# A change to a kernel

A Trainium2 kernel in Tile. Each change is traced through the code before it is run; then its result is given, and at the end why.

## The inputs

From the reference program:

~~~python
kernel_name = 'mk_conv_seq_d1_conv_nchw384_a830e4'
def setup_inputs(seed: int = 0):
    np.random.seed(seed)
    _w = jnp.asarray
    def _rec_inputs():
        import jax
        import jax.numpy as jnp
        _gk = jax.random.key(seed)
        x = -0.0005058 + 1 * jax.random.normal(jax.random.fold_in(_gk, 1), (4, 384, 48, 48), jnp.float32)
        return x
    x = _rec_inputs()
    def _L0_conv_setup():
        import jax, jax.numpy as jnp
        import numpy as np
        from jax import lax
        DIM = 384
        NUM_HEADS = 8
        HEAD_DIM = DIM // NUM_HEADS
        KS = 7
        LN_EPS = 1e-06
        BN_EPS = 1e-05
        def _layernorm(t, g, b):
            mu = jnp.mean(t, axis=-1, keepdims=True)
            var = jnp.mean(jnp.square(t - mu), axis=-1, keepdims=True)
            return (t - mu) * lax.rsqrt(var + LN_EPS) * g + b
        key = jax.random.key(seed)
        ks = jax.random.split(key, 8)
        B, C, H, W = (4, DIM, 48, 48)
        x = jax.random.normal(ks[0], (B, C, H, W), dtype=jnp.float32)
        conv_w = jax.random.normal(ks[1], (C, 1, KS, KS), dtype=jnp.float32) * (1.0 / KS)
        bn_gamma = jnp.ones((C,), jnp.float32)
        bn_beta = jnp.zeros((C,), jnp.float32)
        bn_mean = jnp.zeros((C,), jnp.float32)
        bn_var = jnp.ones((C,), jnp.float32)
        ln_gamma = jnp.ones((C,), jnp.float32)
        ln_beta = jnp.zeros((C,), jnp.float32)
        qkv_w = jax.random.normal(ks[2], (3 * C, C), dtype=jnp.float32) * C ** (-0.5)
        qkv_b = jnp.zeros((3 * C,), jnp.float32)
        proj_w = jax.random.normal(ks[3], (C, C), dtype=jnp.float32) * C ** (-0.5)
        proj_b = jnp.zeros((C,), jnp.float32)
        return dict(x=x, conv_w=conv_w, bn_gamma=bn_gamma, bn_beta=bn_beta, bn_mean=bn_mean, bn_var=bn_var, ln_gamma=ln_gamma, ln_beta=ln_beta, qkv_w=qkv_w, qkv_b=qkv_b, proj_w=proj_w, proj_b=proj_b)
    _L0_conv_all = _L0_conv_setup()
    _L0_conv_in = {k: v for k, v in _L0_conv_all.items() if k in ('conv_w', 'bn_gamma', 'bn_beta', 'bn_mean', 'bn_var', 'ln_gamma', 'ln_beta', 'qkv_w', 'qkv_b', 'proj_w', 'proj_b', )}
    del _L0_conv_all
    return {
        "x": x,
        "L0_conv_conv_w": _L0_conv_in["conv_w"],
        "L0_conv_bn_gamma": _L0_conv_in["bn_gamma"],
        "L0_conv_bn_beta": _L0_conv_in["bn_beta"],
        "L0_conv_bn_mean": _L0_conv_in["bn_mean"],
        "L0_conv_bn_var": _L0_conv_in["bn_var"],
        "L0_conv_ln_gamma": _L0_conv_in["ln_gamma"],
        "L0_conv_ln_beta": _L0_conv_in["ln_beta"],
        "L0_conv_qkv_w": _L0_conv_in["qkv_w"],
        "L0_conv_qkv_b": _L0_conv_in["qkv_b"],
        "L0_conv_proj_w": _L0_conv_in["proj_w"],
        "L0_conv_proj_b": _L0_conv_in["proj_b"],
    }
~~~

## The kernel

This version passes the check below. Parts that the changes do not touch are left out, as marked.

~~~python
from collections import deque
from contextlib import ExitStack
from itertools import chain, cycle
import concourse.bass as bass
import concourse.tile as tile
from concourse import mybir
from concourse.masks import make_identity
from concourse._compat import with_exitstack
F32 = mybir.dt.float32
AF = mybir.ActivationFunctionType
ALU = mybir.AluOpType
AX = mybir.AxisListType
P = 128
NH = 8
HD = 48
KS = 7
LN_EPS = 1e-6
BN_EPS = 1e-5
SAFE = 1e15
RG = 8
BATCH = 6
NSLOT = 12
X_SLOTS = 4, 7
# ... lines 24 to 29 stand in the diff
    tails = a[288:384].rearrange("(h c r) f -> h r c f", h=2, c=3)
    return [(0, heads[0]), (48, tails[0]), (64, heads[1]), (112, tails[1])]
@with_exitstack
def unshifted_pass(
    ctx: ExitStack,
    tc: tile.TileContext,
    x: bass.AP,
    conv_w: bass.AP,
    bn: bass.AP,
# ... lines 39 to 46 left out
    inside: bass.AP,
    judge,
):
    nc = tc.nc
    B, C, N = x.shape
    W = 48
    H = N // W
    CC = C // P
    G = RG * W
    NG = N // G
    NB = G // P
    NP = NH // 2
    KB = N // P
    SCALE = float(HD) ** -0.5
    HA = HD + 1
    NT = B * NG
    PAD = KS // 2
    const = ctx.enter_context(tc.tile_pool(name="const", bufs=1))
    big = ctx.enter_context(tc.tile_pool(name="big", bufs=1))
    work = ctx.enter_context(tc.tile_pool(name="work", bufs=2))
    dram = ctx.enter_context(tc.tile_pool(name="dram", bufs=2, space=bass.MemoryType.DRAM))
    ps_r = ctx.enter_context(tc.tile_pool(name="ps_r", bufs=2, space=bass.MemoryType.PSUM))
    ps_o = ctx.enter_context(tc.tile_pool(name="ps_o", bufs=2, space=bass.MemoryType.PSUM))
# ... lines 70 to 76 left out
    def two_banks():
        return next(either)()
    def over_chunks(a):
        return a.rearrange("p (o g) -> p o g", o=1).to_broadcast([P, CC, G])
    def load_packed(dst, src, queue=nc.sync, tails=None):
        for p0, piece in segments(src):
            by = tails if tails and p0 % 64 else queue
            by.dma_start(out=dst[p0 : p0 + piece.shape[0]], in_=piece)
    xn = {}
    def load_x(b, g):
        t = big.tile([P, CC, G], F32, tag=f"xn{g}", name=f"xn{b}_{g}")
        load_packed(t, x[b, :, g * G : (g + 1) * G])
        xn[b, g] = t
    slabs = {}
    def load_slab(b, g, tails=None):
        first, end = max(0, g * RG - PAD), min(H, (g + 1) * RG + PAD)
        t = work.tile([P, CC, (RG + 2 * PAD) * W], F32, tag="slab", name=f"slab{b}_{g}")
        load_packed(t[:, :, 0 : (end - first) * W], x[b, :, first * W : end * W], tails=tails)
        slabs[b, g] = (t, first, end)
# ... lines 96 to 101 left out
    natural = const.tile([P, CC, T0 + 3], F32, tag="natural", name="natural")
    norms = const.tile([P, 6, CC], F32, tag="norms", name="norms")
    vec = const.tile([P, CC, T0 + 3], F32, tag="vec", name="vec")
    cw, shift, gain, beta = vec[:, :, 0:T0], vec[:, :, T0], vec[:, :, T0 + 1], vec[:, :, T0 + 2]
    inv = const.tile([P, CC], F32, tag="inv", name="inv")
    neg_half = const.tile([P, CC], F32, tag="neg_half", name="neg_half")
    qk_vec = const.tile([P, 2, CC], F32, tag="qk_vec", name="qk_vec")
    vbp = const.tile([P, CC, 1], F32, tag="vbp", name="vbp")
    pb = const.tile([P, CC], F32, tag="pb", name="pb")
    ident = const.tile([P, P], F32, tag="ident", name="ident")
    mean_w = const.tile([P, P], F32, tag="mean_w", name="mean_w")
    eps = const.tile([P, 1], F32, tag="eps", name="eps")
    nc.gpsimd.memset(neg_half, -0.5)
# ... lines 115 to 120 stand in the diff
    nc.scalar.dma_start(out=taps_in, in_=conv_w)
    load_slab(0, 0)
    load_x(0, 0)
    nc.gpsimd.tensor_scalar_add(inv, norms[:, 3], BN_EPS)
    nc.gpsimd.tensor_tensor(inv, inv, neg_half, ALU.pow)
    nc.vector.tensor_copy(natural[:, :, T0 + 1 :], norms[:, 4:6].rearrange("p v c -> p c v"))
    nc.vector.tensor_mul(inv, inv, norms[:, 0])
    nc.vector.tensor_mul(natural[:, :, T0], norms[:, 2], inv)
    nc.vector.tensor_sub(natural[:, :, T0], norms[:, 1], natural[:, :, T0])
    for c in range(CC):
        nc.vector.tensor_scalar(
            natural[:, c, 0:T0], taps_in[:, c], inv[:, c : c + 1], None, ALU.mult
        )
    queues = cycle((nc.gpsimd, nc.scalar, nc.gpsimd))
    for c in range(CC):
        for r, n, first in ((0, HD, 0), (64, HD, 1), (48, 16, 6), (112, 16, 7)):
            head = first + 2 * c if first < 6 else first
            ch = head * HD + (16 * c if first >= 6 else 0)
            while n:
                part = min(n, P - ch % P)
                next(queues).dma_start(
                    out=vec[r : r + part, c, :],
                    in_=natural[ch % P : ch % P + part, ch // P, :],
                )
                r, n, ch = r + part, n - part, ch + part
    w_qk = const.tile([P, CC, 2, CC, P], F32, tag="w_qk", name="w_qk")
    w_v = const.tile([P, CC, C], F32, tag="w_v", name="w_v")
    w_o = const.tile([P, CC, C], F32, tag="w_o", name="w_o")
    diagonals = [
        work.tile([P, 2, C], F32, tag="pt", name="pt", bufs=5) for _ in range(-(-PE_TAPS // 6))
    ]
    staged = [
        big.tile([P, CC, C], F32, tag=f"k{NG - 1 - i}", name=f"staged{i}") for i in range(2)
    ]
    load_packed(w_v, qkv_wT[:, 2 * C :])
    load_packed(staged[1], qkv_wT[:, C : 2 * C])
    load_packed(staged[0], qkv_wT[:, 0:C])
    load_x(0, 1)
    for g in range(2, NG):
        load_x(0, g)
    with nc.allow_non_contiguous_dma(reason="a few vectors, once"):
        for j in range(2):
            r = 64 * j
            nc.gpsimd.dma_start(out=qk_vec[r : r + HD], in_=qk_b[j, :, :, 0:CC])
            for c in range(CC):
                nc.gpsimd.dma_start(
                    out=qk_vec[r + HD : r + 64, :, c], in_=qk_b[j, 16 * c : 16 * c + 16, :, CC]
                )
        load_packed(vbp, v_b.rearrange("o c -> c o"), nc.gpsimd)
    nc.gpsimd.dma_start(out=pb, in_=proj_b)
    load_packed(w_o, proj_wT)
    loads.close()
    taps = sorted(range(KS * KS), key=lambda t: (abs(t // KS - PAD), abs(t % KS - PAD)))
    accs = {}
    def window(slab, a, g, first, end, c, tap):
        dy, dx = tap // KS - PAD, tap % KS - PAD
        r0, r1 = max(g * RG, -dy), min((g + 1) * RG, H - dy)
        c0, c1 = max(0, -dx), min(W, W - dx)
        if r0 >= r1:
            return None
        img = slab[:, c, : (end - first) * W].rearrange("p (h w) -> p h w", w=W)
        a = a.rearrange("p (h w) -> p h w", w=W)
        return (
            img[:, r0 + dy - first : r1 + dy - first, c0 + dx : c1 + dx],
            a[:, r0 - g * RG : r1 - g * RG, c0:c1],
        )
    def conv_ops(t):
        b, g = divmod(t, NG)
        if t + 1 < NT:
            load_slab(*divmod(t + 1, NG))
        slab, first, end = slabs[b, g]
        acc = work.tile([P, CC, G], F32, tag="acc", name=f"acc{t}", bufs=3)
# ... lines 193 to 212 stand in the diff
        for i, tap in enumerate(taps[:PE_TAPS]):
            nc.scalar.mul(diagonal(i), ident, cw[:, 0, tap : tap + 1])
    first_sum = accumulator()[:, 0, :G]
    coming_products = deque(enumerate(taps[:PE_TAPS]))
    def first_products(n):
        slab, first, end = slabs[0, 0]
        for _ in range(n):
            i, tap = coming_products.popleft()
            src, part = window(slab, first_sum, 0, first, end, 0, tap)
            nc.tensor.matmul(
                part, lhsT=diagonal(i), rhs=src, start=i == 0, stop=i == PE_TAPS - 1
            )
    def norm_slots(t):
        return (6, 9) if t else (8, 10)
    def spare(t, s, half):
# ... lines 228 to 234 stand in the diff
        if g:
            time -= {(2, 0): 0.7, (4, 1): 1.4}.get((s, half), 0.0)
        if t == 0:
            time -= {(7, 1): 1.1, (8, 1): 1.4, (9, 1): 1.1, (11, 0): 5.0}.get((s, half), 0.0)
        elif t + 1 < NT:
            time -= {(5, 1): 2.3, (6, 1): 2.2, (7, 1): 2.3, (9, 0): 0.4, (10, 0): 4.5}.get(
# ... lines 241 to 258 stand in the diff
    due = [
        (points.index(("slot", t - 1, norm_slots(t - 1)[0], 0)), t * each) for t in range(1, NT)
    ]
    share = {}
    def plan(done):
        done = float(done)
        given = round(done)
        for i, point in enumerate(points):
            ahead = [(sum(room[i:end]), n - done) for end, n in due if end > i]
            rate = max((n / time for time, n in ahead[: 2 * NG]), default=0.0)
            done += rate * room[i]
            share[point] = round(done) - given
            given = round(done)
    def convolve(*point):
        for _ in range(share[point]):
            next(stream)
    few = G // 32
    def spread(s):
        return s.rearrange("p (k i) -> p k i", i=1).to_broadcast([P, few, 32])
    class Norm:
        def __init__(self, src):
            self.src = src
            self.buf = work.tile([P, CC, G], F32, tag="sq", name="sq")
        def squares(self):
            nc.scalar.activation(self.buf, self.src, AF.Square)
        def square_jobs(self):
            for c in range(CC):
                yield lambda c=c: nc.scalar.activation(
                    self.buf[:, c, :], self.src[:, c, :], AF.Square
                )
        def add(self, src):
            nc.vector.tensor_add(self.buf[:, 0, :], src[:, 0, :], src[:, 1, :])
            nc.vector.tensor_add(self.buf[:, 0, :], self.buf[:, 0, :], src[:, 2, :])
        def sum(self):
            self.add(self.src)
        def sum_squares(self):
            self.add(self.buf)
        def mean(self):
            self.m = two_banks()[:, 0, :G]
            nc.tensor.matmul(self.m, lhsT=mean_w, rhs=self.buf[:, 0, :], start=True, stop=True)
        def mean_kept(self):
# ... lines 300 to 302 left out
            nc.scalar.copy(self.m, m)
        def mean_of(self, src):
            self.m = two_banks()[:, 0, :G]
            project(self.m, lambda c: mean_w, lambda c: src[:, c, :])
        def centre(self):
            nc.vector.tensor_sub(self.src, self.src, over_chunks(self.m))
        def root(self):
            y, u = self.buf[:, 1, :], self.buf[:, 2, :]
            nc.scalar.activation(u, self.m, AF.Ln, bias=eps)
            nc.scalar.activation(y, u, AF.Exp, scale=-0.5)
            nc.scalar.activation(u, y, AF.Square)
        def newton(self):
            y, u = self.buf[:, 1, :], self.buf[:, 2, :]
            nc.vector.scalar_tensor_tensor(u, self.m, eps, u, ALU.add, ALU.mult)
            nc.vector.scalar_tensor_tensor(u, u, -1.0, y, ALU.add, ALU.mult)
            nc.vector.scalar_tensor_tensor(y, u, -0.5, y, ALU.mult, ALU.add)
            return over_chunks(y)
        def out(self):
            part = work.tile([P, few], F32, tag="part", name="part")
            parts = dram.tile([32, 4, few], F32, tag="parts", name="parts")
            self.four = work.tile([P, 4 * few], F32, tag="four", name="four")
            nc.vector.transpose(self.buf[:, 1, :], self.buf[:, 0, :])
            nc.vector.tensor_reduce(
                part, self.buf[:, 1, :].rearrange("p (k i) -> p k i", i=32), AX.X, ALU.add
            )
            nc.sync.dma_start(out=parts.rearrange("i q k -> q i k"), in_=part)
            nc.sync.dma_start(
# ... lines 330 to 332 left out
                .to_broadcast([4, 32, 4 * few]),
            )
        def few_in(self):
            self.v = work.tile([P, few], F32, tag="few", name="few")
            nc.vector.tensor_reduce(
                self.v, self.four.rearrange("p (q k) -> p k q", k=few), AX.X, ALU.add
            )
        def few_centre(self):
# ... lines 341 to 343 left out
            nc.vector.scalar_tensor_tensor(
                self.src, over_chunks(m), -1.0 / C, self.src, ALU.mult, ALU.add
            )
        def few_variance(self):
            self.few_in()
            nc.vector.tensor_scalar(self.v, self.v, 1.0 / C, LN_EPS, ALU.mult, ALU.add)
        def few_root(self):
            self.y = work.tile([P, few], F32, tag="few_y", name="few_y")
            self.u = work.tile([P, few], F32, tag="few_u", name="few_u")
            nc.scalar.activation(self.u, self.v, AF.Ln)
            nc.scalar.activation(self.y, self.u, AF.Exp, scale=-0.5)
            nc.scalar.activation(self.u, self.y, AF.Square)
        def few_newton(self):
            u, y = self.u, self.y
            nc.vector.tensor_mul(u, u, self.v)
            nc.vector.scalar_tensor_tensor(u, u, -1.0, y, ALU.add, ALU.mult)
            nc.vector.scalar_tensor_tensor(y, u, -0.5, y, ALU.mult, ALU.add)
            nc.vector.transpose(self.buf[:, 2, :], spread(y))
            return over_chunks(self.buf[:, 2, :])
        def scale(self, rs):
            nc.vector.tensor_mul(self.src, self.src, rs)
    def project(dst, weights, src, n=G):
        for c in range(CC):
            nc.tensor.matmul(dst, lhsT=weights(c), rhs=src(c), start=c == 0, stop=c == CC - 1)
    def gather_tails(dst, src):
        for c in range(CC):
            for r in (0, 64):
                nc.sync.dma_start(
                    out=dst[r + 16 * c : r + 16 * c + 16], in_=src[r + HD : r + 64, c, :]
                )
    keys, values = {}, {}
    def from_x(b, g, before=None, ao=None):
        src = xn[b, g]
# ... lines 377 to 384 left out
        def value(blk, r):
            project(
                r[:, :C],
                lambda c: src[:, c, blk * P : (blk + 1) * P],
                lambda c: w_v[:, c, :],
            )
            yield
            nc.scalar.copy(v[:, blk, :, 0:HD], r[:, :C].rearrange("p (h d) -> p h d", d=HD))
            yield
        def key(u, r):
            project(r[:, :G], lambda c: w_qk[:, c, 1, u, :], lambda c: src[:, c, :])
            yield
            nc.scalar.activation(
                k[:, u, :], r[:, :G], AF.Identity, bias=qkb[:, 1, u : u + 1]
# ... lines 399 to 401 left out
            yield
        def query(u, r):
            project(r[:, :G], lambda c: w_qk[:, c, 0, u, :], lambda c: src[:, c, :])
            queries_of_group.append(r)
            yield
            if u == CC - 1:
                for i, q in enumerate(queries_of_group):
                    nc.scalar.activation(
                        src[:, i, :], q[:, :G], AF.Identity, bias=qkb[:, 0, i : i + 1]
                    )
            yield
        def output(co, r):
            project(r[:, :G], lambda c: w_o[:, c, co * P : (co + 1) * P], lambda c: ao[:, c, :])
            yield
            finish(before, co, r[:, :G])
            yield
        todo = [(value, i) for i in range(NB)] + [(key, i) for i in range(CC)]
        todo += [(query, i) for i in range(CC)]
        if ao is not None:
            todo += [(output, i) for i in range(CC)]
        while todo:
            r = two_banks()
            steps = [f(i, r[:, j, :]) for j, (f, i) in enumerate(todo[:2])]
            todo = todo[2:]
            for step in steps + steps:
# ... lines 427 to 456 stand in the diff
    def scale_rows(i, c):
        heads = staged[i][:, c, 0:288].rearrange("p (u h d) -> p u h d", h=2, d=HD)
        tails = staged[i][:, c, 288:384].rearrange("p (h u r) -> p h u r", h=2, r=16)
        for h in range(2):
# ... lines 461 to 471 stand in the diff
        for co in range(CC):
            project(
                m[:, co : co + 1],
                lambda c: w_o[:, c, co * P : (co + 1) * P],
                lambda c: vbp[:, c, :],
            )
        added = const.tile([P, CC], F32, tag="inv", name="added")
        nc.scalar.copy(added, m)
        nc.vector.tensor_add(pb, pb, added)
    queries = {}
    def local_end(t, rs):
        acc = accs[t]
        nc.vector.tensor_mul(acc, acc, rs)
    def query_end(t):
        acc = accs.pop(t)
        q = xn[divmod(t, NG)]
        q3 = work.tile([P, G], F32, tag="qt", name=f"qt{t}")
        queries[t] = q, q3
        for c in range(CC):
            nc.vector.scalar_tensor_tensor(
                q[:, c, :], acc[:, c, :], gain[:, c : c + 1], q[:, c, :], ALU.mult, ALU.add
            )
        gather_tails(q3, q)
    outputs = {}
    ended = []
    def pair_out():
        if not ended:
            return
        t, p, sums = ended[0]
        if p == 0:
            ao = work.tile([P, CC, G], F32, tag="ao", name=f"ao{t}")
            ao3 = work.tile([P, G], F32, tag="aot", name=f"aot{t}", bufs=1)
            den = dram.tile([NH, G], F32, tag="den", name=f"den{t}")
            outputs[t] = ao, ao3, den
        ao, ao3, den = outputs[t]
        dst = ao[:, p, :] if p < CC else ao3
        nc.scalar.copy(dst[0 : 64 + HA], sums[0 : 64 + HA, 0, :G])
    def pair_add():
        if not ended:
            return
        t, p, sums = ended.pop()
        ao, ao3, den = outputs[t]
        dst = (ao[:, p, :] if p < CC else ao3)[0 : 64 + HA]
        nc.vector.tensor_add(dst, sums[0 : 64 + HA, 1, :G], dst)
        for j in range(2):
            r = 64 * j
            nc.sync.dma_start(out=den[2 * p + j : 2 * p + j + 1], in_=dst[r + HD : r + HA])
        if p == NP - 1:
            for c in range(CC):
                for r in (0, 64):
                    nc.sync.dma_start(
                        out=ao[r + HD : r + 64, c, :], in_=ao3[r + 16 * c : r + 16 * c + 16]
                    )
    def divide(t):
        few = NH * G // P
        rd = work.tile([P, few], F32, tag="rd", name="rd")
        rb = work.tile([P, CC, G], F32, tag="rb", name="rb", bufs=1)
        rden = dram.tile([NH, G], F32, tag="rden", name=f"rden{t}")
        nc.sync.dma_start(out=rd, in_=outputs[t][2].rearrange("h (k f) -> (h k) f", f=few))
        nc.vector.reciprocal(rd, rd)
        for bound, op in ((SAFE, ALU.is_le), (1 / SAFE, ALU.is_ge)):
            nc.vector.scalar_tensor_tensor(inside, rd, bound, inside, op, ALU.mult)
        nc.sync.dma_start(out=rden.rearrange("h (k f) -> (h k) f", f=few), in_=rd)
        heads = rden[0:6].rearrange("(c h) n -> h c n", h=2)
        for j in range(2):
            r = 64 * j
            last = rden[6 + j : 7 + j].rearrange("o (x n) -> o x n", x=1)
            nc.sync.dma_start(
                out=rb[r : r + HD], in_=heads[j : j + 1].to_broadcast([HD, CC, G])
            )
            nc.sync.dma_start(out=rb[r + HD : r + 64], in_=last.to_broadcast([16, CC, G]))
        return rb
    residuals = {}
    def load_residual(t):
        b, g = divmod(t, NG)
        xr = work.tile([P, CC, G], F32, tag="xr", name=f"xr{t}")
        nc.sync.dma_start(
            out=xr, in_=x[b, :, g * G : (g + 1) * G].rearrange("(c p) n -> p c n", p=P)
        )
        residuals[t] = xr
    held = {}
    def hold(t):
        held[t] = dram.tile([P, CC, G], F32, tag=f"held{t % NG}", name=f"held{t}", bufs=1)
        nc.sync.dma_start(out=held[t], in_=outputs[t][0])
    def fetch(t):
# ... lines 557 to 569 stand in the diff
    jobs = deque()
    weighing = deque()
    sums = None
    def score(t, p, kb):
        q, q3 = queries[t]
        k, k3 = keys[t // NG, kb // NB]
        blk = kb % NB
        r = ring()
        for j in range(2):
            rows = slice(64 * j, 64 * j + HD)
            kk, qq = (k[rows, p, :], q[rows, p, :]) if p < CC else (k3[rows], q3[rows])
# ... lines 581 to 588 left out
        pt = work.tile([P, 2, G], F32, tag="pt", name="pt", bufs=5)
        nc.scalar.activation(pt, r[:, :, :G], AF.Exp, scale=SCALE)
# ... lines 591 to 593 left out
    def weigh():
# ... lines 595 to 598 left out
        for i, h in enumerate(halves):
            for j in range(2):
                first = (kb % NB * NH + 2 * p + j) * HA
                nc.tensor.matmul(
                    sums[halves[j], i, :G],
                    lhsT=values[t // NG, kb // NB][h, first : first + 64],
# ... lines 605 to 622 left out
    stream = chain(*(conv_ops(t) for t in range(NT)))
    n_first = 0
    def convolve_first(n):
        nonlocal n_first
        n_first += n
        for _ in range(n):
            next(stream)
    def add_products():
        a = accs[0][:, 0, :]
# ... lines 632 to 695 stand in the diff
        if g == 0 and b:
            rest()
            pair_out()
            pair_add()
            load_x(b, NG - 1)
            norms_x = {}
            for gk in range(NG):
# ... lines 703 to 709 stand in the diff
                if new is not None:
                    norms_x[gk] = Norm(xn[b, new])
                    norms_x[gk].sum()
                    norms_x[gk].out()
                next(making)
                if old:
                    old.few_variance()
                    old.few_root()
                if gk == 1:
                    query_end(t)
                    rb = divide(t - 1)
                if gk == 2:
                    last_ao = outputs[t - 1][0]
                    nc.vector.tensor_mul(last_ao, last_ao, rb)
                convolve("kv", t, gk, 1)
                next(making)
                convolve("kv", t, gk, 2)
                if new is not None:
                    norms_x[gk].few_centre()
                    norms_x[gk].squares()
                next(making)
                convolve("kv", t, gk, 3)
                if old:
                    old.scale(old.few_newton())
                next(making)
                convolve("kv", t, gk, 4)
                if new is not None:
                    norms_x[gk].sum_squares()
                    norms_x[gk].out()
                next(making)
                if gk < NG - 2:
# ... lines 741 to 747 stand in the diff
            if s % (KB // BATCH) == 0:
                pair_out()
# ... lines 750 to 763 stand in the diff
                local_end(t + 1, norm.few_newton() if t else norm.newton())
                if g < NG - 1:
                    query_end(t + 1)
            if coming and s == X_SLOTS[0] + 1:
                jobs.extend(norm_x.square_jobs())
            if following and s == first + 1:
                jobs.extend(norm.square_jobs())
            if coming and s == X_SLOTS[1]:
                norm_x.few_variance()
            if t and following and s == second:
                norm.few_variance()
# ... lines 775 to 777 left out
            if t == 0 and s in (first, second):
                norm.mean_kept()
# ... lines 780 to 782 left out
            if coming and s == X_SLOTS[1]:
                norm_x.few_root()
            if following and s == second:
                norm.few_root() if t else norm.root()
            if s == first and t == 0:
                norm.centre()
            convolve("slot", t, s, 1)
            if coming and s == X_SLOTS[0]:
                norm_x.few_centre()
            if t and following and s == first:
                norm.few_centre()
            if s == OUT_SLOT and g:
                ao = outputs[t - 1][0]
# ... lines 796 to 802 stand in the diff
                norm_x.sum_squares()
                norm_x.out()
            if following and s == first - 1:
                norm = Norm(accs[t + 1])
                norm.sum()
                if t:
                    norm.out()
            if following and s == first + 1:
                norm.sum_squares()
                if t:
                    norm.out()
    rest()
    pair_out()
# ... lines 816 to 840 stand in the diff
    with tc.tile_pool(name="keep", bufs=1) as keep:
        inside = keep.tile([P, few], F32, tag="inside", name="inside")
        outside = keep.tile([P, few], F32, tag="outside", name="outside")
        ones = keep.tile([P, 1], F32, tag="ones_col", name="ones_col")
        total = keep.tile([1, 1], F32, tag="total", name="total")
        flag = keep.tile([1, 1], mybir.dt.int32, tag="flag", name="flag")
        counts = []
        nc.vector.memset(inside, 1.0)
        nc.vector.memset(ones, 1.0)
        def count(m):
            nc.vector.tensor_scalar(outside, inside, 0.5, None, ALU.is_lt)
            counts.append(m[0:1, :few])
            nc.tensor.matmul(counts[0], lhsT=ones, rhs=outside, start=True, stop=True)
# ... lines 854 to 861 stand in the diff
def shifted_pass(
    ctx: ExitStack,
    tc: tile.TileContext,
    x: bass.AP,
    conv_w: bass.AP,
    bn: bass.AP,
    ln: bass.AP,
    ln_pair: bass.AP,
# ... lines 870 to 875 left out
):
    nc = tc.nc
    B, C, N = x.shape
    W = 48
    H = N // W
    CC = C // P
    G = RG * W
    NG = N // G
    NB = G // P
    NP = NH // 2
    KB = N // P
    SCALE = float(HD) ** -0.5
    HA = HD + 1
    KP = 64 + HA
    const = ctx.enter_context(tc.tile_pool(name="const", bufs=1))
    work = ctx.enter_context(tc.tile_pool(name="work", bufs=2))
    kv = ctx.enter_context(tc.tile_pool(name="kv", bufs=NG + 1))
    ps_s = ctx.enter_context(tc.tile_pool(name="ps_s", bufs=2, space=bass.MemoryType.PSUM))
    ps_o = ctx.enter_context(tc.tile_pool(name="ps_o", bufs=1, space=bass.MemoryType.PSUM))
    ps_m = ctx.enter_context(tc.tile_pool(name="ps_m", bufs=3, space=bass.MemoryType.PSUM))
# ... lines 896 to 898 left out
    def load_x(b):
        t = const.tile([P, CC, N], F32, tag="x", name=f"x{b}")
        for c in range(CC):
            nc.sync.dma_start(out=t[:, c, :], in_=x[b, c * P : (c + 1) * P, :])
        x_tiles[b] = t
    load_x(0)
    ident = const.tile([P, P], F32, tag="ident", name="ident")
    make_identity(nc, ident)
    neg_half = const.tile([P, NB], F32, tag="neg_half", name="neg_half")
    nc.gpsimd.memset(neg_half, -0.5)
    def load(name, src, shape):
        t = const.tile(shape, F32, tag=name, name=name)
        nc.scalar.dma_start(out=t, in_=src)
        return t
    cw = load("cw", conv_w, [P, CC, KS * KS])
# ... lines 914 to 916 left out
    vb = load("vb", v_b.to_broadcast([P, C]), [P, C])
    ln_p = const.tile([P, 2, NP], F32, tag="ln_p", name="ln_p")
    qkb = const.tile([P, 2, NP], F32, tag="qkb", name="qkb")
    nc.gpsimd.memset(ln_p, 0.0)
    nc.gpsimd.memset(qkb, 0.0)
    ones = const.tile([1, NP], F32, tag="ones", name="ones")
    nc.gpsimd.memset(ones, 1.0)
    for j in range(2):
        r = 64 * j
        nc.scalar.dma_start(out=ln_p[r : r + HD], in_=ln_pair[j])
        nc.scalar.dma_start(out=qkb[r : r + HD], in_=qk_b[j])
        nc.scalar.dma_start(out=qkb[r + HD : r + HA, 1, :], in_=ones)
    nc.vector.tensor_add(qkb[:, 0, :], qkb[:, 0, :], ln_p[:, 1, :])
    w_qk = const.tile([P, CC, 2, NH, 64], F32, tag="w_qk", name="w_qk")
    w_v = const.tile([P, CC, C], F32, tag="w_v", name="w_v")
    w_o = const.tile([P, CC, C], F32, tag="w_o", name="w_o")
    nc.gpsimd.memset(w_qk, 0.0)
    for c in range(CC):
        rows = qkv_wT[c * P : (c + 1) * P, :]
        for i in (1, 0):
            nc.scalar.dma_start(
                out=w_qk[:, c, i, :, 0:HD],
                in_=rows[:, i * C : (i + 1) * C].rearrange("p (h d) -> p h d", d=HD),
            )
        nc.scalar.dma_start(out=w_v[:, c, :], in_=rows[:, 2 * C :])
        nc.scalar.dma_start(out=w_o[:, c, :], in_=proj_wT[c * P : (c + 1) * P, :])
    inv = const.tile([P, CC], F32, tag="inv", name="inv")
    shift = const.tile([P, CC], F32, tag="shift", name="shift")
# ... lines 945 to 980 left out
    def x_normalized(b, g):
        xs = x_tiles[b]
        kept = {}
        def dst(xt, blk):
# ... lines 985 to 990 left out
        for c in range(CC):
# ... lines 992 to 996 left out
            nc.scalar.activation(
# ... lines 998 to 1000 left out
                bias=ln_sb[:, 1, c : c + 1],
                scale=ln_sb[:, 0, c : c + 1],
# ... lines 1003 to 1042 left out
    taps = sorted(range(KS * KS), key=lambda t: t != KS * KS // 2)
    queries, residuals = {}, {}
    def q_part(b, g):
# ... lines 1046 to 1049 left out
        acc = work.tile([P, CC, G], F32, tag="acc", name="acc", bufs=1)
        for c in range(CC):
            img = xs[:, c, :].rearrange("p (h w) -> p h w", w=W)
            a = acc[:, c, :].rearrange("p (h w) -> p h w", w=W)
            for t in taps:
# ... lines 1055 to 1059 left out
                src = img[:, r0 + dy : r1 + dy, c0 + dx : c1 + dx]
                dst = a[:, r0 - g * RG : r1 - g * RG, c0:c1]
# ... lines 1062 to 1095 left out
    def max_part(b, g, p):
        q = queries[b, g][p]
        part = work.tile([P, 2 * NB, NG], F32, tag="part", name="part")
# ... lines 1099 to 1114 left out
        nc.vector.tensor_reduce(neg, part, AX.X, ALU.max, negate=True)
# ... lines 1116 to 1126 left out
    outputs = {}
    def pair_output(b, g, p, osb):
        if p == 0:
            outputs[b, g] = work.tile([P, NB, NH, HD], F32, tag="ao", name="ao", bufs=1)
        ao = outputs[b, g]
# ... lines 1132 to 1147 left out
    def group_output(b, g):
        ao = outputs.pop((b, g))
# ... lines 1150 to 1161 left out
        for co in range(CC):
# ... lines 1163 to 1189 left out
    def finish():
        while behind:
            advance(1)
    def attention(b, g, p, ahead, units):
# ... lines 1194 to 1207 left out
        last = None
        for kb in range(KB):
# ... lines 1210 to 1226 left out
            last = (kb, pt)
# ... lines 1228 to 1266 left out
def kernel(**inputs):
# ... lines 1268 to 1271 left out
    B, C, H, W = x.shape
# ... lines 1273 to 1293 left out
    arrays, args = {}, []
    for name, a in laid.items():
        a = np.ascontiguousarray(a)
        arrays[f"in_{name}_dram"] = a
        args.append(
            nc.dram_tensor(
# ... lines 1300 to 1302 left out
    args.append(nc.dram_tensor("out_0_dram", (B, C, H * W), F32, kind="ExternalOutput").ap())
# ... lines 1304 to 1307 left out
~~~

## The check

Each version is built for the chip and then run in the instruction-level simulator with its race detector on. The run must end, and the outputs must be finite and agree with the reference within bounds. A version can fail by a data race, a semaphore race, a deadlock, NaN or inf, wrong values, a read of memory that it has not written, or a refusal by the build. The simulator fills memory that was never written with NaN and refuses most reads of bytes that still belong to an earlier tile. Tile gives a tile its slot at its first write; tiles of one tag take their slots in the order in which the code first writes them, while other ready work may be reordered; a deadlock over slots is found when the kernel is built.

## Change 1, to the kernel above

~~~diff
--- before.py
+++ after.py
@@ -24,6 +24,7 @@
 X_LATER = 3
 OUT_SLOT = 4
 LAG = 2
+AHEAD = 8
 PE_TAPS = 10
 def segments(a: bass.AP):
     heads = a[0:288].rearrange("(c h d) f -> h d c f", c=3, h=2)
@@ -115,6 +116,8 @@
     make_identity(nc, ident)
     nc.gpsimd.memset(mean_w, 1.0 / C)
     nc.gpsimd.memset(eps, LN_EPS)
+    one = const.tile([P, 1], F32, tag="one", name="one")
+    nc.gpsimd.memset(one, 1.0)
     nc.sync.dma_start(out=norms[:, 0:4], in_=bn)
     nc.scalar.dma_start(out=norms[:, 4:6], in_=ln)
     taps_in = big.tile([P, CC, T0], F32, tag="kt0", name="taps_in")
@@ -193,20 +196,23 @@
         accs[t] = acc
         if t == 0:
             nc.vector.memset(acc[:, 0, :], 0.0)
-        for i, tap in enumerate(taps):
-            for c in range(CC) if t or i >= PE_TAPS else range(1, CC):
-                part = window(slab, acc[:, c, :], g, first, end, c, tap)
-                if not part:
-                    continue
-                src, dst = part
-                weight = cw[:, c, tap : tap + 1]
-                if tap == taps[0]:
-                    nc.vector.tensor_scalar(
-                        dst, src, weight, shift[:, c : c + 1], ALU.mult, ALU.add
-                    )
-                else:
-                    nc.vector.scalar_tensor_tensor(dst, src, weight, dst, ALU.mult, ALU.add)
-                yield
+        order = [(tap, c) for tap in taps for c in range(CC)]
+        if t == 0:
+            mine = [(tap, 0) for tap in taps[PE_TAPS:]]
+            order = mine[:AHEAD] + [o for o in order if o[1]] + mine[AHEAD:]
+        for tap, c in order:
+            part = window(slab, acc[:, c, :], g, first, end, c, tap)
+            if not part:
+                continue
+            src, dst = part
+            weight = cw[:, c, tap : tap + 1]
+            if tap == taps[0]:
+                nc.vector.tensor_scalar(
+                    dst, src, weight, shift[:, c : c + 1], ALU.mult, ALU.add
+                )
+            else:
+                nc.vector.scalar_tensor_tensor(dst, src, weight, dst, ALU.mult, ALU.add)
+            yield
     def diagonal(i):
         return diagonals[i // 6].rearrange("p i f -> p (i f)")[:, i % 6 * P : i % 6 * P + P]
     def make_diagonals():
@@ -228,7 +234,7 @@
         b, g = divmod(t, NG)
         first, second = norm_slots(t)
         time = 3.8 - (0.7 if s % 3 == 0 and half else 0.0)
-        if b + 1 < B and g >= X_LATER:
+        if b + 1 < B and g >= later(b + 1):
             time -= {(3, 1): 2.3, (4, 1): 2.2, (5, 1): 2.3, (7, 0): 0.4, (8, 0): 2.6}.get(
                 (s, half), 0.0
             )
@@ -241,18 +247,20 @@
                 (s, half), 0.0
             )
         return max(0.3, time)
-    def spare_at_keys(g, h):
+    def later(b):
+        return X_LATER + (b == 1)
+    def spare_at_keys(b, g, h):
         time = 4.6 - {0: 0.6, 4: 1.2}.get(h, 0.0)
-        if g < NG - X_LATER:
+        if g < later(b):
             time -= {0: 2.3, 2: 2.2, 4: 2.3}.get(h, 0.0)
-        if 0 < g <= NG - X_LATER:
+        if 0 < g <= later(b):
             time -= {1: 0.4, 3: 2.6}.get(h, 0.0)
         return time - {(1, 1): 2.7, (2, 1): 1.4}.get((g, h), 0.0)
     points, room = [], []
     for t in range(NT):
         if t % NG == 0 and t:
             points += [("kv", t, g, h) for g in range(NG) for h in range(5)]
-            room += [spare_at_keys(g, h) for g in range(NG) for h in range(5)]
+            room += [spare_at_keys(t // NG, g, h) for g in range(NG) for h in range(5)]
         points += [("slot", t, s, h) for s in range(NSLOT) for h in range(2)]
         room += [spare(t, s, h) for s in range(NSLOT) for h in range(2)]
     each = CC * KS * KS
@@ -427,30 +435,42 @@
                 next(step)
             yield
     qkb = const.tile([P, 2, CC], F32, tag="qkb", name="qkb")
-    rows = [None] * CC
+    row = work.tile([P, CC, P], F32, tag="rb", name="row", bufs=1)
+    def of_row(i):
+        return slice(0, 1) if i == 2 else slice(64, 65)
     def shift_rows(some):
         r = two_banks()
+        for c in range(CC):
+            for i in some:
+                nc.tensor.matmul(
+                    r[of_row(i), i % 2, :C],
+                    lhsT=beta[:, c : c + 1],
+                    rhs=staged[i][:, c, :] if i < 2 else w_v[:, c, :],
+                    start=c == 0,
+                    stop=c == CC - 1,
+                )
+        for i in some:
+            src, dst = r[of_row(i), i % 2, :C], row[of_row(i)]
+            dst = dst.rearrange("o u (h d) -> o u h d", h=2)
+            nc.scalar.copy(
+                dst[:, :, :, 0:HD], src[:, 0:288].rearrange("o (u h d) -> o u h d", h=2, d=HD)
+            )
+            nc.scalar.copy(
+                dst[:, :, :, HD:64],
+                src[:, 288:384].rearrange("o (h u r) -> o u h r", h=2, r=16),
+            )
+    def columns(some):
+        m = two_banks()[:, :, 0:CC]
         for j, i in enumerate(some):
-            rows[i] = r[0:1, j, :C]
-            project(
-                rows[i],
-                lambda c: beta[:, c : c + 1],
-                lambda c: staged[i][:, c, :] if i < 2 else w_v[:, c, :],
-            )
-    def rows_out(some):
-        row = work.tile([P, C, CC], F32, tag="rb", name="row", bufs=1)
-        row = row.rearrange("p c n -> p (c n)")[0:1, 0 : C * len(some)]
-        row = row.rearrange("o (c n) -> o c n", n=len(some))
-        for j, i in enumerate(some):
-            nc.scalar.copy(row[:, :, j], rows[i])
-        bias = dram.tile([C, len(some)], F32, tag=f"bias{some[0]}", name="bias", bufs=1)
-        columns = const.tile(
-            [P, CC, len(some)], F32, tag=f"columns{some[0]}", name=f"columns{some[0]}"
-        )
-        nc.scalar.dma_start(out=bias.rearrange("(o c) i -> o c i", o=1), in_=row)
-        with nc.allow_non_contiguous_dma(reason="a few vectors, once"):
-            load_packed(columns, bias, nc.gpsimd)
-        return columns
+            for c in range(CC):
+                nc.tensor.matmul(
+                    m[:, j, c : c + 1],
+                    lhsT=row[of_row(i), c, :],
+                    rhs=one[of_row(i)],
+                    start=True,
+                    stop=True,
+                )
+        return m
     def scale_values():
         for c in range(CC):
             nc.scalar.mul(w_v[:, c], w_v[:, c], gain[:, c : c + 1])
@@ -461,11 +481,11 @@
             w = w_qk[:, c, i, :, 64 * h : 64 * h + 64]
             nc.scalar.mul(w[:, :, 0:HD], heads[:, :, h, :], gain[:, c : c + 1])
             nc.scalar.mul(w[:, :, HD:64], tails[:, h, :, :], gain[:, c : c + 1])
-    def key_bias(columns):
-        nc.vector.tensor_add(qkb[:, 1, :], qk_vec[:, 1, :], columns[:, :, 0])
-        nc.vector.tensor_add(vbp, vbp, columns[:, :, 1:2])
-    def query_bias(columns):
-        nc.vector.tensor_add(qkb[:, 0, :], qk_vec[:, 0, :], columns[:, :, 0])
+    def key_bias(m):
+        nc.vector.tensor_add(qkb[:, 1, :], qk_vec[:, 1, :], m[:, 0, :])
+        nc.vector.tensor_add(vbp[:, :, 0], vbp[:, :, 0], m[:, 1, :])
+    def query_bias(m):
+        nc.vector.tensor_add(qkb[:, 0, :], qk_vec[:, 0, :], m[:, 0, :])
         nc.vector.tensor_add(qkb[:, 0, :], qkb[:, 0, :], beta)
     def output_bias():
         m = ring()[:, 0, 0:CC]
@@ -557,13 +577,13 @@
         ao = work.tile([P, CC, G], F32, tag="af", name=f"af{t}")
         nc.sync.dma_start(out=ao, in_=held[t])
         return ao
-    def finish(t, co, m):
+    def finish(t, co, m, queue=nc.sync):
         b, g = divmod(t, NG)
         xr = residuals[t]
         nc.vector.scalar_tensor_tensor(
             xr[:, co, :], m, pb[:, co : co + 1], xr[:, co, :], ALU.add, ALU.add
         )
-        nc.sync.dma_start(
+        queue.dma_start(
             out=out[b, co * P : (co + 1) * P, g * G : (g + 1) * G], in_=xr[:, co, :]
         )
     halves = [slice(64 * i, 64 * i + 64) for i in range(2)]
@@ -632,64 +652,59 @@
         nc.vector.scalar_tensor_tensor(a, first_sum, shift[:, 0:1], a, ALU.add, ALU.add)
     make_diagonals()
     first_products(3)
-    convolve_first(2)
     norm = Norm(xn[0, 0])
     norm.mean_of(norm.src)
-    first_products(1)
-    shift_rows((2, 1))
-    convolve_first(4)
+    convolve_first(AHEAD)
     norm.centre()
     norm.squares()
-    columns = rows_out((1, 2))
-    convolve_first(4)
+    first_products(3)
+    shift_rows((2, 1))
+    scale_values()
+    convolve_first(12)
     norm.mean_of(norm.buf)
     norm.root()
-    shift_rows((0,))
-    first_products(6)
-    scale_values()
-    columns_q = rows_out((0,))
-    convolve_first(4)
-    norm.scale(norm.newton())
+    first_products(4)
+    m = columns((1, 2))
     for c in range(CC):
         scale_rows(1, c)
+    norm.scale(norm.newton())
+    key_bias(m)
     for g in range(NG):
         last = g == NG - 1
         making = from_x(0, g)
         next(making)
-        if g == 0:
-            scale_rows(0, 0)
-        convolve_first(10 if last else 4)
+        convolve_first(4)
+        norm = Norm(accs[0] if last else xn[0, g + 1])
+        norm.sum()
+        norm.mean()
         if g == 0:
             add_products()
-        norm = Norm(accs[0] if last else xn[0, g + 1])
-        norm.sum()
-        if g == 0:
-            key_bias(columns)
-        if last:
-            next(making)
-        norm.mean()
-        convolve_first(3)
+        convolve_first(5)
         norm.centre()
         norm.squares()
         next(making)
         if g == 0:
-            scale_rows(0, 1)
-            scale_rows(0, 2)
+            shift_rows((0,))
         convolve_first(3)
         norm.sum_squares()
         norm.mean()
         norm.root()
+        if g == 0:
+            for c in range(CC):
+                scale_rows(0, c)
         next(making)
         if g == 0:
-            query_bias(columns_q)
-        next(making)
-        next(making, None)
-        convolve_first(5 if last else 13)
+            m = columns((0,))
+        convolve_first(8 if last else 13)
         if last:
             local_end(0, norm.newton())
-            query_end(0)
         else:
             norm.scale(norm.newton())
+        if g == 0:
+            query_bias(m)
+        next(making)
+        next(making)
+    query_end(0)
     plan(n_first - (each - PE_TAPS))
     for t in range(NT):
         b, g = divmod(t, NG)
@@ -703,7 +718,7 @@
                 before = t - NG + gk
                 load_residual(before)
                 making = from_x(b, gk, before, ao if gk < NG - 1 else outputs[before][0])
-                new = X_LATER + gk if X_LATER + gk < NG else None
+                new = NG - later(b) + gk if gk < later(b) else None
                 old = norms_x.get(gk - 1)
                 next(making)
                 convolve("kv", t, gk, 0)
@@ -741,7 +756,7 @@
                     ao = fetch(before + 1)
         following = t + 1 < NT
         next_image = b + 1 < B
-        coming = next_image and g >= X_LATER
+        coming = next_image and g >= later(b + 1)
         first, second = norm_slots(t)
         for s in range(NSLOT):
             attend(t, s, 0)
@@ -750,14 +765,16 @@
             if s == 2 and g:
                 rb = divide(t - 1)
             if s == 0 and coming:
-                load_x(b + 1, g - X_LATER)
+                load_x(b + 1, g - later(b + 1))
             if s == NSLOT - 4 and g == NG - 1:
                 ao = fetch(t - g)
                 if next_image:
-                    for later in range(X_LATER, NG - 1):
-                        load_x(b + 1, later)
+                    for gx in range(NG - later(b + 1), NG - 1):
+                        load_x(b + 1, gx)
                 else:
                     load_residual(t - g)
+                    load_residual(t - g + 1)
+                    coming_ao = fetch(t - g + 1)
             if coming and s == X_SLOTS[1] + 1:
                 norm_x.scale(norm_x.few_newton())
             if following and s == second + 1:
@@ -796,7 +813,7 @@
                 nc.vector.tensor_mul(ao, ao, rb)
                 hold(t - 1)
             if coming and s == X_SLOTS[0] - 1:
-                norm_x = Norm(xn[b + 1, g - X_LATER])
+                norm_x = Norm(xn[b + 1, g - later(b + 1)])
                 norm_x.sum()
                 norm_x.out()
             if coming and s == X_SLOTS[0] + 1:
@@ -816,25 +833,30 @@
     pair_add()
     for before in range(NT - NG, NT):
         last = before == NT - 1
-        if last:
-            ao = outputs[before][0]
-            nc.vector.tensor_mul(ao, ao, rb)
-        else:
-            load_residual(before + 1)
+        if before == NT - NG + 1:
+            judge[0](two_banks()[:, 0, :])
         for co in range(CC):
             if co % 2 == 0:
                 r = two_banks()
             m = r[:, co % 2, :G]
             project(m, lambda c: w_o[:, c, co * P : (co + 1) * P], lambda c: ao[:, c, :])
-            finish(before, co, m)
+            finish(before, co, m, nc.scalar)
+        ao = coming_ao
+        if before + 3 < NT:
+            coming_ao = fetch(before + 2)
+        else:
+            coming_ao = outputs[NT - 1][0]
         if before + 2 < NT:
-            ao = fetch(before + 1)
+            load_residual(before + 2)
         if before == NT - NG:
             rb = divide(NT - 1)
         if before == NT - NG + 1:
-            judge[0](two_banks()[:, 0, :])
+            judge[1]()
         if before == NT - NG + 2:
-            judge[1]()
+            nc.vector.tensor_mul(outputs[NT - 1][0], outputs[NT - 1][0], rb)
+        if before == NT - 2:
+            n_outside = judge[2]()
+    return n_outside
 def conv_attention(tc: tile.TileContext, *args):
     nc = tc.nc
     few = NH * RG * 48 // P
@@ -854,8 +876,9 @@
         def decide():
             nc.vector.tensor_reduce(total, counts[0], AX.X, ALU.add)
             nc.vector.tensor_copy(flag, total)
-        unshifted_pass(tc, *args, inside, (count, decide))
-        n_outside = nc.values_load(flag[0:1, 0:1])
+        def read():
+            return nc.values_load(flag[0:1, 0:1])
+        n_outside = unshifted_pass(tc, *args, inside, (count, decide, read))
         with tc.If(n_outside > 0):
             shifted_pass(tc, *args)
 @with_exitstack
~~~

### Trace

1. Hunks in order.
- `AHEAD = 8`; new const tile `one` [128,1], GpSimd memset.
- `conv_ops`: for t=0, 8 chunk-0 taps first, then chunks 1 and 2, then the rest of chunk 0.
- `later(b)`: 4 for b=1, 3 otherwise; used in `spare`, `spare_at_keys`, `new`, `coming`, `load_x`.
- `row` [128,3,128], tag "rb", one slot; `shift_rows` writes PSUM partitions 0 and 64; `columns` replaces the DRAM round trip with K=1 matmuls into `two_banks()`.
- `key_bias`, `query_bias` read PSUM `m`.
- `finish` takes a queue.
- Prologue reordered; counts of `convolve_first` changed.
- Last image: second `load_residual` (tag "xr") and `fetch` (tag "af") ahead; tail loop reordered; `values_load` moved inside.

2. Conv order for t=0. `mine` has 39 taps; `[o for o in order if o[1]]` has 98, starting with the centre tap, which writes the whole chunk by `tensor_scalar`. Chunk 0 is memset first, and `taps[0]` is absent from `mine`. Total 137 = `each - PE_TAPS`. In group 0 dy=-3 gives r0=3 < r1=8, so every window yields. Prologue count: 8+12 = 20; g=0..4 give 4+5+3+13 = 25 each, 125; g=5 gives 4+5 before `centre`. `Norm(accs[0]).sum()` at g=5 comes after 20+125+4 = 149 ≥ 137 steps, and `add_products` ran at g=0. `first_products` 3+3+4 = 10. Counts agree.

3. `from_x` yields: 9 jobs (3 values, 3 keys, 3 queries) in pairs give 5 yields; the prologue calls `next(making)` five times per g, the last two bare. No exhaustion. Order of needs at g=0: yield 1 is values 0,1 (`scale_values` done); yield 2 is value 2 and key 0 (`scale_rows(1,c)`, `key_bias` done); yield 3 is keys 1,2; yield 4 is queries 0,1, after `scale_rows(0,c)`; yield 5 reads `qkb[:,0]`, written by `query_bias` just before yield 4. `shift_rows((2,1))` reads `w_v` before `scale_values` rewrites it, as traced.

4. `shift_rows((2,1))`: i=2 writes `r[0:1, 0, :384]`, i=1 writes `r[64:65, 1, :384]`. Different banks, so the interleaved `start=c == 0` of one group cannot clear the other's bits. Both read 128 partitions, the same row tile. Output start 64 is a legal column position. Copies: 288 columns as (u=3,h=2,d=48) into `dst[..., 0:48]`, 96 as (h,u,r) into `48:64`; together all 3×128 columns of that row are written, matching `segments`. `shift_rows((0,))` rewrites `row[64:65]` after `columns((1,2))` has read it; the tile's write-after-read is tracked.

5. `columns((1,2))`: j=0 is i=1, `lhsT=row[64:65, c, :]`, `rhs=one[64:65]`, row tile at 64, bank 0; j=1 is i=2, row tile at 0, bank 1. Do two row tiles write one bank? The Trainium skill's "PSUM — Partial Sum Buffer" says different row tiles must not access one bank at once; here `m[:, j, ...]` puts them in separate banks. Each matmul has `start=True, stop=True` on its own column, and clearing bits leaves data. `key_bias` takes `m[:,0]` (i=1, keys) and `m[:,1]` (i=2, values), one PSUM input per instruction. Neighbours on TensorE: `first_products(4)` writes the accumulator tile, a different live tile. Between `columns` and the bias adds no further `two_banks()` is called.

6. Tag "rb" with one slot: `row` is last read at `columns((0,))`; the first `divide` comes at t=1. `staged[0]` holds tag "k5", last read at g=0; keys of group 5 are written at g=5. No wait cycle. The body of `two_banks` and the `k` tags are left out.

7. `later`. Image 1 (`later`=4): `coming` at g=4,5 loads and normalises x groups 0,1; slot 8 of g=5 loads `range(2,5)` = 2,3,4; group 5 loads at the key phase; `new` = 2+gk for gk<4 gives 2,3,4,5. Group 2's norm starts at gk=0 and is scaled as `old` at gk=1, before `from_x(1,2)`; group 5 is scaled at gk=4. Images 2,3 (`later`=3): groups 0..2 early, `range(3,5)`, `new` = 3,4,5, the old values. `load_x(1,0)` reuses tag "xn0", whose queries were last read at t=0. All six groups are covered. The loop variable was renamed to `gx`, so `later` is not shadowed.

8. Tail, tags "xr" and "af", two slots each (`work` has bufs=2). At t=23, s=8: `fetch(18)`, `load_residual(18)`, `load_residual(19)`, `fetch(19)`. `held[19]` was written at t=20; earlier "xr"/"af" tiles ended in image 3's key phase. Both slots fill.
- before=18: finish 18; ao=af19; `fetch(20)` waits for af18's readers, traced earlier; `load_residual(20)` waits for xr18's stores on the scalar queue; `divide(23)`.
- 19: `judge[0]` after `divide(23)`; ao=af20; fetch 21; residual 21; `judge[1]`.
- 20: ao=af21; 23<24 so fetch 22 (`hold(22)` at t=23, s=4); residual 22; `outputs[23][0] *= rb`.
- 21: ao=af22; `coming_ao=outputs[23][0]`; residual 23.
- 22: ao=outputs[23][0]; `judge[2]`.
- 23: projects the divided tile with `residuals[23]`.
Each group meets its own `ao` and residual, every slot wait points backward in trace order, and no store queued on ScalarE depends on a load stuck behind it on the sync queue: xr20's load waits for stores of 18, which need only af18, xr18.

9. `judge[0](two_banks()[:,0,:])` at before=19; then co=0 and co=2 take two more. Could the count tile block them? `counts[0]` is read by `decide` on VectorE, traced after `finish(19, 2)`. If co=2's tile needs the count's slot, its release needs `decide`. `two_banks` alternates by `next(either)`, so the count tile and co=2's tile come from the same pool, and each PSUM pool has `bufs=2`: a second slot exists. The tags are in left-out lines, and `sums` of the last pair is already released.

10. `values_load(flag)` is traced after `decide` writes `flag`, at before=22, inside the pools' lifetime. The register is used by `tc.If` after the pass; `flag` lives in `keep`. How the builder carries the value across the pool exit is not stated in the Trainium skill. SBUF growth: `one` is added, `columns*` tiles are removed, `row` fits inside the "rb" slot of 3×384 floats.

11. Weighing. No printed line shows a race, an unwritten read or a slot cycle. The riskiest new access is the pair of K=1 matmuls from row tiles 64 and 0 into one PSUM tile; `m[:, j, c : c + 1]` closes it by giving each its own bank. Next come the count tile's slot in the tail and the moved `values_load`, both partly resting on unprinted lines. The version is expected to pass.

Verdict before the run: it passes the check (chance of passing: 72 in 100).

### Result

The version passed the check. It also gave the right result on a Trainium2 chip.

## Why change 1 passed

A near version failed with a data race:

~~~text
PsumBankConflict: PSUM bank conflict (core 0): PE WRITE(r_284) and the earlier PE WRITE(r_284) both use PSUM bank 2, partitions 0-31, and nothing orders them: the earlier instruction is PE instruction #25 and engine PE is only synchronized with PE instructions through #15. PSUM collision: two Tensor Engine matmuls from different row tiles (stationary operands at SBUF partitions 64 and 0, tiling mode 32x128) write the same PSUM bank quadrant (partitions 0-127 and 0-127) without ordering. The PE array runs different row tiles of one tiling mode concurrently; on trn2 this is NRT error 1004 (PSUM_COLLISION) at 4 or more fp32 columns per matmul and silently wrong sums at 1-2 columns.
[cut]
~~~

From that version to this one:

~~~diff
--- before.py
+++ after.py
@@ -461,10 +461,13 @@
             )
     def columns(some):
-        m = two_banks()[:, 0, 0 : CC * len(some)].rearrange("p (i c) -> p i c", c=CC)
+        m = two_banks()[:, :, 0:CC]
         for j, i in enumerate(some):
             for c in range(CC):
                 nc.tensor.matmul(
-                    m[:, j, c : c + 1], lhsT=row[of_row(i), c, :], rhs=one[of_row(i)],
-                    start=True, stop=True,
+                    m[:, j, c : c + 1],
+                    lhsT=row[of_row(i), c, :],
+                    rhs=one[of_row(i)],
+                    start=True,
+                    stop=True,
                 )
         return m
~~~

The riskiest new code is `columns((1, 2))`. Its K=1 matmuls take the stationary operand from `row[of_row(i), c, :]`: partition 64 for i=1, partition 0 for i=2. These are two row tiles, and both write all 128 PSUM partitions.

The deciding rule comes from the Trainium skill, "PSUM — Partial Sum Buffer": different row tiles may not access one bank at the same time, and software must keep them apart. The message agrees.

The line that keeps it right is `m = two_banks()[:, :, 0:CC]`. With it, `m[:, j, c : c + 1]` sends j=0 to the tile's first bank and j=1 to its second, so each bank is written by one row tile only.

The near version used `two_banks()[:, 0, 0 : CC * len(some)]`, which puts all six columns in one bank: columns 0 to 2 from the tile at 64, columns 3 to 5 from the tile at 0. Its message names exactly this: "stationary operands at SBUF partitions 64 and 0", both writing `r_284` in bank 2 with nothing ordering them. Disjoint columns gave no protection. Each matmul writes one column, the case for which the message gives silently wrong sums on trn2; no run of that version on a chip is shown.

The trace in hindsight. Step 5 decided it: it asked whether two row tiles write one bank and closed on `m[:, j, ...]`.

Step 5 is right in "Between `columns` and the bias adds no further `two_banks()` is called": between `columns((0,))` and `query_bias(m)` no such call stands, nor before `key_bias(m)`, so the claim holds on recount of the printed order; the remaining counts (137, 149, 10, five yields) also hold. Step 6 is false in one detail: the body of `two_banks` is printed, `return next(either)()`; what is left out is the definition of `either`.

Steps 6, 9 and 10 rested on what is not printed: the definition of `either`, the `k` tags of the key tiles, the PSUM tags, and the builder's handling of `values_load`. The build and run settle those doubts: no slot deadlock for the count tile, and the moved `values_load` was accepted.

To carry over. When a change adds small-K matmuls of one tiling mode whose stationary operands start at different SBUF partitions, check that outputs covering the same PSUM quadrants land in different banks or are ordered by a wait or an explicit drain; separate columns of one bank are not enough.
